# A change to a kernel

A Trainium2 kernel in raw Bass. Each change is traced through the code before it is run; then its result is given, and at the end why.

## The inputs

From the reference program:

~~~python
kernel_name = 'mk_sandwich_d1_jaxref_r8_9dc564'
~~~

The reference program's inputs, by name, type and shape:

~~~text
L0_attn_x: float32 [8, 256, 128]
L0_attn_W_qkv: float32 [128, 384]
L0_attn_b_qkv: float32 [384]
L0_attn_W_out: float32 [128, 128]
L0_attn_b_out: float32 [128]
L0_attn_rel_bias: float32 [257, 16]
L0_ffn_w1_w: float32 [512, 128]
L0_ffn_w1_s: float32 [512]
L0_ffn_w2_w: float32 [512, 128]
L0_ffn_w2_s: float32 [512]
L0_ffn_h1_w: float32 [512, 512]
L0_ffn_h1_s: float32 [512]
L0_ffn_h2_w: float32 [512, 512]
L0_ffn_h2_s: float32 [512]
L0_ffn_w3_w: float32 [128, 512]
L0_ffn_w3_s: float32 [128]
~~~

## The kernel

This version passes the check below. Parts that the changes do not touch are left out, as marked.

~~~python
import concourse.bass as bass
from concourse import mybir
from contextlib import ExitStack
F32 = mybir.dt.float32
F32R = mybir.dt.float32r
I32 = mybir.dt.int32
AX = mybir.AxisListType
ALU = mybir.AluOpType
ACT = mybir.ActivationFunctionType
B, S, D = 8, 256, 128
H, DK = 16, 8
HID = 512
P = 128
EPS = 1e-5
TOK = B * S
NT = TOK // P
TPB = S // P
MAX_REL = 128
REL = 2 * MAX_REL + 1
WIN = P + S
EXT = WIN + P - 1
CH = 512
NCH = TOK // CH
TPC = CH // P
NK = HID // P
PAIRS = H // 2
GROUPS = H // 4
HALF = H // 2
PARTS = 4
KROWS = PARTS * DK
VC = DK + 1
PADS = 128
PRING = 4
W1, W2, W_H1, W_H2, W3 = 0, HID, 2 * HID, 2 * HID + NK * HID, 2 * HID + 2 * NK * HID
WCOLS = W3 + NK * D
WPIECE = 512
def windows(ap, start, step, count, width):
    return bass.AP(tensor=ap.tensor, offset=ap.offset + start, ap=[list(ap.ap[0]), [step, count], [1, width]])
def reverse(ap):
    n = ap.shape[-1]
    return bass.AP(tensor=ap.tensor, offset=ap.offset + n - 1, ap=[list(ap.ap[0]), [-1, n]])
def reverse_rows(ap):
    (row, m), (_, n) = ap.ap[1], ap.ap[2]
    return bass.AP(tensor=ap.tensor, offset=ap.offset + n - 1, ap=[list(ap.ap[0]), [row, m], [-1, n]])
def twice(ap):
    return bass.AP(tensor=ap.tensor, offset=ap.offset, ap=[list(ap.ap[0]), [0, 2], list(ap.ap[1])])
def build(nc, x, wq, wk, wv, bq, bk, bv, wo, bo, ext, ext_max, w1, s1, w2, s2, h1, h1s, h2, h2s, w3, w3s,
          ident_in, out):
    ctx = ExitStack()
    with ctx:
        def sb(name, shape, dt=F32):
            return ctx.enter_context(nc.sbuf_tensor(name, shape, dt))
        def sem(name):
            return ctx.enter_context(nc.semaphore(name))
# ... lines 55 to 70 left out
        z_parts = sb("z_parts", [P, 2, TOK], F32R)
        w_hi = sb("w_hi", [P, WCOLS], F32R)
# ... lines 73 to 83 left out
        g_parts = room[:, 0:2 * NK * TOK].rearrange("p (a k n) -> p a k n", a=2, k=NK)
# ... lines 85 to 105 left out
        w_lo = big[:, 0:WCOLS]
# ... lines 107 to 109 left out
        hs = sb("hs", [P, 4, NK])
        w3s_sb = sb("w3s_sb", [P, 1])
        act_f = ring[:, 0:2 * NK * CH].rearrange("p (a k n) -> p a k n", a=2, k=NK)
        gate = sb("gate", [P, 2, CH])
        y3T = y_and_z[:, 0:CH]
        x_norm = (xn, y_and_z[:, :].rearrange("p (t d) -> p t d", t=TPC))
        st = [ctx.enter_context(nc.psum_tensor(f"st{i}", [P, 2, 2 * S], F32)) for i in range(2)]
        ms = [ctx.enter_context(nc.psum_tensor(f"ms{i}", [P, 2, S], F32)) for i in range(2)]
        pv = ctx.enter_context(nc.psum_tensor("pv", [P, 512], F32))
        misc = ctx.enter_context(nc.psum_tensor("misc", [P, 512], F32))
        bank = [st[0][:, 0, :], st[0][:, 1, :], st[1][:, 0, :], st[1][:, 1, :],
                ms[0][:, :, :].rearrange("p a n -> p (a n)"), ms[1][:, :, :].rearrange("p a n -> p (a n)"),
                pv[:, :], misc[:, :]]
        TBANK, QBANK, KBANK = (0, 4), (1, 5), (2, 7)
        HBANK = ((0, 1, 2, 3), (4, 5, 6, 3))
        q_dram = nc.dram_tensor("q_parts", (2, P, TOK), F32, kind="Internal").ap()
        k_dram = nc.dram_tensor("k_parts", (3, P, TOK), F32, kind="Internal").ap()
# ... lines 127 to 132 left out
        ffn_w_in = [sem(f"ffn_w_in{i}") for i in range(5)]
# ... lines 134 to 157 left out
        ms_read = sem("ms_read")
# ... lines 159 to 163 left out
        oT_set = sem("oT_set")
# ... lines 165 to 169 left out
        y_read = sem("y_read")
# ... lines 171 to 175 left out
        z_hi_set = sem("z_hi_set")
        z_lo_set = sem("z_lo_set")
        w_hi_set = sem("w_hi_set")
        w_lo_set = sem("w_lo_set")
# ... lines 180 to 183 left out
        up_ready = sem("up_ready")
        silu_done = sem("silu_done")
        gate_set = sem("gate_set")
        g_hi_set = sem("g_hi_set")
        g_lo_pool = sem("g_lo_pool")
        g_lo_dve = sem("g_lo_dve")
# ... lines 190 to 205 left out
        def layer_parts(c, i, k):
            if i == 0:
                return a1_parts[:, 0, k, :], a1_parts[:, 1, k, :]
            tok = bass.ds(c * CH, CH)
            return g_parts[:, 0, k, tok], g_parts[:, 1, k, tok]
        ROW_DMAS = PARTS
        PARTS_OUT = 5 * 16
        def load_table(eng, g):
            eng.dma_start(bias_raw[g][:, :, :],
                          bass.AP(tensor=ext.tensor, offset=4 * g * EXT,
                                  ap=[[1, P], [EXT, 4], [1, WIN]])).then_inc(raw_in[g % 2], 16)
        scale = float(1.0 / DK ** 0.5)
        def matrix_of(piece):
            return sum(piece * WPIECE >= at for at in (W2, W_H1, W_H2, W3))
        WPIECES = WCOLS // WPIECE
        PIECES_AT = ((), (0, 1), (), (2,), (3, 4), (5,), (6, 7), (8, 9, 10))
        @block.sync
        def _(sp):
            xv = x.rearrange("(t p) d -> p t d", p=P)
            for c, (dst, src) in enumerate(((ident, ident_in), (wq_sb, wq), (wk_sb, wk), (wv_sb, wv))):
                sp.dma_start(xs[:, c * TPC:(c + 1) * TPC, :], xv[:, c * TPC:(c + 1) * TPC, :]).then_inc(x_in[c], 16)
                sp.dma_start(dst[:, :], src).then_inc(qkv_w_in, 16)
            def load_bias_max(half):
                sp.dma_start(bias_max[:, HALF * half:HALF * (half + 1), :],
                             bass.AP(tensor=ext_max.tensor, offset=HALF * half * EXT,
                                     ap=[[1, P], [EXT, HALF], [1, WIN]])).then_inc(max_bias_in[half], 16)
            load_bias_max(0)
            def store_parts(c):
                tok = slice(c * CH, (c + 1) * CH)
                sp.wait_ge(qk_hi_set, c * 2 + 2)
                sp.dma_start(q_dram[0, :, tok], qk_hi[c][:, 0, :].bitcast(F32)).then_inc(parts_out[c > 0], 16)
                for plane in (0, 2):
                    sp.dma_start(k_dram[plane, :, tok], qk_hi[c][:, 1, :].bitcast(F32)).then_inc(parts_out[c > 0], 16)
                sp.wait_ge(qk_lo_set, c * 2 + 2)
                sp.dma_start(q_dram[1, :, tok], qk_lo[c][:, 0, :].bitcast(F32)).then_inc(parts_out[c > 0], 16)
                sp.dma_start(k_dram[1, :, tok], qk_lo[c][:, 1, :].bitcast(F32)).then_inc(parts_out[c > 0], 16)
            def load_rows(b, par, half):
                for c in range(0, PARTS, 2):
                    r = 2 * 32 * half + DK * c
                    for rows, dram, part in ((q_rows, q_dram, 0), (k_rows, k_dram, c // 2)):
                        src = bass.AP(tensor=dram.tensor, offset=(part * P + half * HALF) * TOK + b * S,
                                      ap=[[H * TOK, 2 * DK], [TOK, HALF], [1, S]])
                        sp.dma_start(rows[r:r + 2 * DK, par, :, :].bitcast(F32), src).then_inc(rows_in[half][par], 16)
            def load_mrow(b, par, half):
                sp.wait_ge(mrow_set, b * 2 + 1 + half)
                r = 64 * half + KROWS
                sp.dma_start(q_rows[r:r + 1, par, :, :].bitcast(F32), mrow[:, half, :].bitcast(F32)).then_inc(mrow_in[half], 16)
            store_parts(0)
            sp.wait_ge(parts_out[0], PARTS_OUT)
            for half in range(2):
                load_rows(0, 0, half)
            load_bias_max(1)
            sp.wait_ge(table_lo_set, 1)
            load_table(sp, 2)
            for half in range(2):
                load_rows(1, 1, half)
            sp.wait_ge(qk_hi_set, NCH * 2)
            sp.wait_ge(qk_lo_set, NCH * 2)
            load_table(sp, 3)
            load_mrow(0, 0, 0)
            for c in range(1, NCH):
                store_parts(c)
            sp.wait_ge(parts_out[1], (NCH - 1) * PARTS_OUT)
            def batch(b, par, more=True, ahead=True):
                load_mrow(b, par, 1)
                if ahead:
                    sp.wait_ge(st_ready, b * PAIRS + PAIRS // 2)
                    load_rows(b + 2, par, 0)
                if more:
                    load_mrow(b + 1, 1 - par, 0)
                if ahead:
                    sp.wait_ge(st_ready, b * PAIRS + PAIRS)
                    load_rows(b + 2, par, 1)
            with sp.Fori(0, (B - 2) // 2) as i:
                batch(i * 2, 0)
                batch(i * 2 + 1, 1)
            batch(B - 2, 0, ahead=False)
            batch(B - 1, 1, more=False, ahead=False)
            ov = out.rearrange("(t p) d -> p t d", p=P)
            for i, (dst, src) in enumerate(((hs[:, 0, :], s1), (hs[:, 1, :], s2), (hs[:, 2, :], h1s), (hs[:, 3, :], h2s),
                                              (w3s_sb[:, :], w3s))):
                sp.dma_start(dst, src).then_inc(scales_in, 16)
            sp.wait_ge(ms_read, B * 2 * PAIRS)
            for i, (at, src) in enumerate(((W1, w1), (W2, w2), (W_H1, h1), (W_H2, h2), (W3, w3))):
                sp.dma_start(w_lo[:, at:at + src.shape[-1]], src).then_inc(ffn_w_in[i], 16)
            with sp.Fori(0, NCH) as c:
                sp.wait_ge(out_set, c + 1)
                sp.dma_start(ov[:, bass.ds(c * TPC, TPC), :], xs[:, bass.ds(c * TPC, TPC), :]).then_inc(out_done, 16)
            sp.wait_ge(out_done, NCH * 16)
        @block.gpsimd
        def _(pool):
            nc.gpsimd.memset(mhalf[:, :], -0.5).then_inc(const_set, 1)
            pool.wait_ge(const_set, 1)
            def inv_std(n, width, at=0):
                pool.wait_ge(var_set, n)
                nc.gpsimd.tensor_tensor(rstd[:, at:at + width], mv[:, at:at + width, 1], mhalf[:, 0:width],
                                        ALU.pow).then_inc(rstd_set, 1)
            for c in range(NCH):
                inv_std(c + 1, TPC, c * TPC)
                if c == 0:
                    nc.gpsimd.memset(vx[:, :, :, DK:VC], 1.0).then_inc(const_set, 1)
            pool.wait_ge(rstd_set, NCH)
            nc.gpsimd.memset(k_rows[KROWS:KROWS + 1, :, :, :].bitcast(F32), 1.0).then_inc(ones_set, 1)
            pool.wait_ge(ones_set, 1)
            r = 64 + KROWS
            nc.gpsimd.memset(k_rows[r:r + 1, :, :, :].bitcast(F32), 1.0).then_inc(ones_set, 1)
            pool.wait_ge(ones_set, 2)
            for g in range(GROUPS):
                pool.wait_ge(table_hi_set, g + 1)
                nc.gpsimd.tensor_tensor(table[:, 1, 4 * g:4 * g + 4, :], reverse_rows(bias_raw[g][:, :, :]),
                                        table[:, 0, 4 * g:4 * g + 4, :].bitcast(F32),
                                        ALU.subtract).then_inc(table_lo_set, 1)
            pool.wait_ge(v_set, NCH)
            def keep_near(b, par):
                nc.gpsimd.tensor_copy(v_near[:, par, :, :, :],
                                      vx[:, bass.ds(b * TPB, TPB), :, :]).then_inc(v_near_set, 1)
            keep_near(0, 0)
            keep_near(1, 1)
            def batch(b, par):
                pool.wait_ge(pv_ready, b * GROUPS + GROUPS)
                keep_near(b + 2, par)
                inv_std(b * 2 + NCH + 1, TPB)
                inv_std(b * 2 + NCH + 2, TPB)
            with pool.Fori(0, (B - 2) // 2) as i:
                batch(i * 2, 0)
                batch(i * 2 + 1, 1)
            for b in (B - 2, B - 1):
                inv_std(b * 2 + NCH + 1, TPB)
                inv_std(b * 2 + NCH + 2, TPB)
            with pool.Fori(0, NCH) as c:
                for k in range(0, NK, 2):
                    pool.wait_ge(g_hi_set, c * NK + (k + 1))
                    tok = bass.ds(c * CH, CH)
                    nc.gpsimd.tensor_tensor(g_parts[:, 1, k, tok], act_f[:, 0, k, :],
                                            g_parts[:, 0, k, tok].bitcast(F32), ALU.subtract).then_inc(g_lo_pool, 1)
            with pool.Fori(0, NCH) as c:
                inv_std(c + NCH + 2 * B + 1, TPC)
        @block.vector
        def _(dve):
            nc.vector.memset(pv[:, :], 0.0).then_inc(psum_zeroed, 1)
            held = [0]
            def hold(semaphore, value):
                dve.wait_ge(semaphore, value)
                if not isinstance(value, int):
                    held[0] += 1
                    nc.vector.memset(pad[0:1, held[0] % PADS:held[0] % PADS + 1], 0.0)
            def moments(src, tiles, base, at=0):
                for t in range(tiles):
                    last = nc.vector.bn_stats(stats[:, t, :], src(t))
                last.then_inc(dve_order, 1)
                hold(dve_order, base + 1)
                for t in range(tiles):
                    last = nc.vector.bn_aggr(mv[:, at + t, :], stats[:, t, :])
                last.then_inc(dve_order, 1)
                dve.wait_ge(dve_order, base + 2)
                var = mv[:, at:at + tiles, 1]
                nc.vector.tensor_scalar(var, var, EPS, None, ALU.add).then_inc(var_set, 1)
            def normalize(dst, src, t, at=0):
                return nc.vector.tensor_scalar(dst, src, mv[:, at + t, 0:1], rstd[:, at + t:at + t + 1],
                                               ALU.subtract, ALU.mult)
            def x_moments(c):
                dve.wait_ge(x_in[c], 16)
                moments(lambda t: xs[:, c * TPC + t, :], TPC, c * 2, c * TPC)
            def x_normalize(c):
                dve.wait_ge(rstd_set, c + 1)
                if c >= 2:
                    dve.wait_ge(xnT_ready, c - 1)
                for t in range(TPC):
                    last = normalize(x_norm[c % 2][:, t, :], xs[:, c * TPC + t, :], t, c * TPC)
                last.then_inc(xn_set, 1)
# ... lines 376 to 380 left out
            dve.wait_ge(qkv_w_in, 112)
            nc.vector.tensor_scalar(bq_sb[:, 0:1], bq_sb[:, 0:1], scale, None, ALU.mult).then_inc(bq_scaled, 1)
            x_moments(3)
            nc.vector.tensor_copy(identr[:, :], ident[:, :]).then_inc(identr_set, 1)
            for c in range(NCH):
                if c + 2 < NCH:
# ... lines 387 to 398 left out
            def maxima(b, s):
                for it in range(TPB):
                    hold(ms_ready, b * (2 * PAIRS) + (2 * s + it + 1))
                    for k in range(2):
                        h = 2 * s + k
                        col = P - it * P
                        last = nc.vector.tensor_tensor_reduce(
                            out=ms[it][:, k, :], in0=ms[it][:, k, :], in1=reverse(bias_max[:, h, WIN - S - col:WIN - col]), scale=1.0,
                            scalar=-3.4e38, op0=ALU.add, op1=ALU.max, accum_out=mx[:, it, h:h + 1])
                    last.then_inc(ms_read, 1)
            base = 2 * NCH
            def weigh(b, it):
                dve.wait_ge(o_ready, b * TPB + it + 1)
                heads = misc[:, :].rearrange("p (h c) -> p h c", h=H)
                n = b * 6 + base + 1 + it
                nc.vector.reciprocal(rsum[:, :], heads[:, :, DK]).then_inc(dve_order, 1)
                dve.wait_ge(dve_order, n)
                nc.vector.tensor_tensor(
                    on[:, it, :].rearrange("p (h d) -> p h d", h=H), heads[:, :, 0:DK],
                    rsum[:, :].rearrange("p (h o) -> p h o", o=1).broadcast_to((P, H, DK)),
                    ALU.mult).then_inc(on_set, 1)
            dve.wait_ge(out_w_in, 32)
            def attn_moments(b):
                dve.wait_ge(y_ready, b + 1)
                nc.vector.tensor_tensor(y[:, :, :], misc[:, 0:TPB * D].rearrange("p (t d) -> p t d", t=TPB),
                                        bo_bc[:, :].rearrange("p (o d) -> p o d", o=1).broadcast_to((P, TPB, D)),
                                        ALU.add).then_inc(y_read, 1)
                hold(y_read, b + 1)
                moments(lambda t: y[:, t, :], TPB, b * 6 + base + 2)
            def residual(b, tile):
                dve.wait_ge(rstd_set, b * 2 + NCH + 1)
                for t in range(TPB):
                    last = normalize(y[:, t, :], y[:, t, :], t)
                last.then_inc(y_norm, 1)
                dve.wait_ge(y_norm, b + 1)
                xb = xs[:, bass.ds(b * TPB, TPB), :] if not isinstance(b, int) else xs[:, TPB * b:TPB * b + TPB, :]
                nc.vector.tensor_tensor(xb, xb, y[:, :, :], ALU.add).then_inc(x1_set, 1)
                hold(x1_set, b + 1)
                moments(lambda t: xs[:, bass.ds(b * TPB + t, 1), :].rearrange("p o d -> p (o d)"), TPB,
                        b * 6 + base + 4)
            def second_norm(b):
                dve.wait_ge(rstd_set, b * 2 + NCH + 2)
                if not (isinstance(b, int) and b == 0):
                    dve.wait_ge(zT_ready, b)
                for t in range(TPB):
                    last = normalize(z[:, t, :], xs[:, bass.ds(b * TPB + t, 1), :].rearrange("p o d -> p (o d)"), t)
                last.then_inc(z_set, 1)
            def z_low(b):
                dve.wait_ge(z_hi_set, b + 1)
                tok = bass.ds(b * S, S)
                nc.vector.tensor_tensor(z_parts[:, 1, tok], misc[:, 0:S], z_parts[:, 0, tok].bitcast(F32),
                                        ALU.subtract).then_inc(z_lo_set, 1)
            def weights_low(piece):
                cols = slice(piece * WPIECE, (piece + 1) * WPIECE)
                dve.wait_ge(w_hi_set, piece + 1)
                nc.vector.tensor_tensor(w_lo[:, cols], w_lo[:, cols], w_hi[:, cols].bitcast(F32),
                                        ALU.subtract).then_inc(w_lo_set, 1)
                dve.wait_ge(w_lo_set, piece + 1)
                nc.vector.tensor_reduce(w_low_max[:, piece:piece + 1], w_lo[:, cols], AX.X, ALU.max,
                                        apply_absolute_value=True).then_inc(w_low_max_set, 1)
            for s in range(PAIRS):
                dve.wait_ge(max_bias_in[s // (PAIRS // 2)], 16)
                maxima(0, s)
            def batch(b, par, post=True, more=True):
                for s in range(PAIRS):
                    if not more:
                        for piece in PIECES_AT[s]:
                            weights_low(piece)
                    if post:
                        if s in (2, 3):
                            weigh(b - 1, s - 2)
                        if s == 5:
                            attn_moments(b - 1)
                        if s == 6:
                            residual(b - 1, None)
                    if more:
                        maxima(b + 1, s)
                    if post and s == 6:
                        second_norm(b - 1)
                    if post and s == 7:
                        z_low(b - 1)
            batch(0, 0, post=False)
            with dve.Fori(0, (B - 2) // 2) as i:
                batch(i * 2 + 1, 1)
                batch(i * 2 + 2, 0)
            batch(B - 1, 1, more=False)
            dve.wait_ge(w_low_max_set, WPIECES)
            nc.vector.tensor_reduce(w_low_top[:, :], w_low_max[:, :], AX.X, ALU.max).then_inc(w_low_top_set, 1)
            weigh(B - 1, 0)
            weigh(B - 1, 1)
            attn_moments(B - 1)
            residual(B - 1, None)
            second_norm(B - 1)
            z_low(B - 1)
            dve.wait_ge(w_low_row, 1)
            nc.vector.tensor_reduce(w_low_any[:, :], bank[0][0:1, 0:P], AX.X, ALU.max).then_inc(w_low_any_set, 1)
            dve.wait_ge(scales_in, 80)
            def gates(c, first=False):
                def low(k):
                    dve.wait_ge(g_hi_set, c * NK + (k + 1))
                    tok = bass.ds(c * CH, CH)
                    nc.vector.tensor_tensor(g_parts[:, 1, k, tok], act_f[:, 0, k, :],
                                            g_parts[:, 0, k, tok].bitcast(F32), ALU.subtract).then_inc(g_lo_dve, 1)
                for k in range(NK):
                    dve.wait_ge(silu_done, c * NK + (k + 1))
                    if not first:
                        if k % 2 == 0:
                            dve.wait_ge(g_lo_pool, c * (NK // 2) + (k // 2 - NK // 2 + 1))
                        else:
                            hold(g_lo_dve, c * (NK // 2) + (k // 2 - NK // 2 + 1))
                    nc.vector.scalar_tensor_tensor(
                        out=act_f[:, 0, k, :], in0=bank[2 * k + 1], scalar=hs[:, 1, k:k + 1],
                        in1=gate[:, k % 2, :], op0=ALU.mult, op1=ALU.mult).then_inc(gate_set, 1)
                    if k == 2:
                        low(1)
                low(3)
            gates(0, first=True)
            with dve.Fori(1, NCH) as c:
                gates(c)
            base3 = base + 6 * B
            def layer_low(c, i):
                for k in range(NK):
                    dve.wait_ge((a1_hi_set, a2_hi_set)[i], c * NK + (k + 1))
                    hi, lo = layer_parts(c, i, k)
                    nc.vector.tensor_tensor(lo, act_f[:, i, k, :], hi.bitcast(F32),
                                            ALU.subtract).then_inc((a1_lo_set, a2_lo_set)[i], 1)
            def last_norm(c):
                dve.wait_ge(y3_set, c + 1)
                moments(lambda t: xn[:, t, :], TPC, c * 2 + base3)
                dve.wait_ge(rstd_set, c + (NCH + 2 * B + 1))
                for t in range(TPC):
                    last = normalize(xn[:, t, :], xn[:, t, :], t)
                last.then_inc(y3_norm, 1)
                dve.wait_ge(y3_norm, c + 1)
                xc = xs[:, bass.ds(c * TPC, TPC), :]
                nc.vector.tensor_tensor(xc, xc, xn[:, :, :], ALU.add).then_inc(out_set, 1)
            layer_low(0, 0)
            layer_low(0, 1)
# ... lines 537 to 542 left out
        def _(act):
            for dst, src in ((bq_sb[:, 0:1], bq), (bq_sb[:, 1:2], bk), (bv_bc, bv.broadcast_to((P, D)))):
                act.dma_start(dst[:, :], src).then_inc(qkv_w_in, 16)
            for dst, src in ((wo_sb, wo), (bo_bc, bo.broadcast_to((P, D)))):
                act.dma_start(dst[:, :], src).then_inc(out_w_in, 16)
            act.wait_ge(qkv_w_in, 112)
            for g in range(2):
                load_table(act, g)
            def keep_xT(c):
                act.wait_ge(xnT_ready, c + 1)
                if c > 0:
                    act.wait_ge(v_ready, c)
                nc.scalar.copy(xT[:, :], bank[TBANK[c % 2]]).then_inc(xT_set, 1)
            def table_high(g):
                act.wait_ge(raw_in[g % 2], 16 * (g // 2 + 1))
                nc.scalar.copy(table[:, 0, 4 * g:4 * g + 4, :], reverse_rows(bias_raw[g][:, :, :])).then_inc(table_hi_set, 1)
            keep_xT(0)
            act.wait_ge(bq_scaled, 1)
            for c in range(NCH):
                if c >= 2:
                    act.wait_ge(qk_lo_set, (c - 1) * 2)
                for i, (ready, banks) in enumerate(((q_ready, QBANK), (k_ready, KBANK))):
                    act.wait_ge(ready, c + 1)
                    nc.scalar.activation(qk_f[:, c % 2, i, :], bank[banks[c % 2]], ACT.Identity,
                                         bias=bq_sb[:, i:i + 1], scale=scale if i == 0 else 1.0).then_inc(qk_f_set, 1)
                if c + 1 < NCH:
                    keep_xT(c + 1)
                for i in range(2):
                    act.wait_ge(qk_f_set, c * 2 + (i + 1))
                    nc.scalar.copy(qk_hi[c][:, i, :], qk_f[:, c % 2, i, :]).then_inc(qk_hi_set, 1)
                if c < 2:
                    table_high(c)
            for g in (2, 3):
                table_high(g)
            def minus_max(b, half):
                act.wait_ge(mT_ready, b * 2 + 1 + half)
                if not (isinstance(b, int) and b == 0):
                    act.wait_ge(mrow_in[half], b * 16)
                nc.scalar.mul(mrow[:, half, :], misc[0:HALF, 0:S], -1.0).then_inc(mrow_set, 1)
            def probabilities(b, s, first=False):
                act.wait_ge(st_ready, b * PAIRS + (s + 1))
                if not (first and s < PRING):
                    act.wait_ge(pv_ready, b * GROUPS + ((s - PRING) // 2 + 1))
                nc.scalar.activation(probs[:, s % PRING, :, :, :].rearrange("p k j n -> p (k j n)"),
                                     st[s % 2][:, :, :].rearrange("p k n -> p (k n)"), ACT.Exp).then_inc(exp_done, 1)
            def keep_weighted(b, par, g):
                act.wait_ge(pv_ready, b * GROUPS + (g + 1))
                nc.scalar.copy(oT[:, par, g, :], pv[:, 0:S]).then_inc(oT_set, 1)
            def keep_onT(b):
                act.wait_ge(onT_ready, b + 1)
                nc.scalar.copy(onT[:, :], misc[:, 0:S]).then_inc(onT_set, 1)
            def keep_zT(b):
                act.wait_ge(zT_ready, b + 1)
                nc.scalar.copy(z_parts[:, 0, bass.ds(b * S, S)], misc[:, 0:S]).then_inc(z_hi_set, 1)
            def weights_high(piece):
                act.wait_ge(ffn_w_in[matrix_of(piece)], 16)
                cols = slice(piece * WPIECE, (piece + 1) * WPIECE)
                nc.scalar.copy(w_hi[:, cols], w_lo[:, cols]).then_inc(w_hi_set, 1)
            minus_max(0, 0)
            act.wait_ge(table_lo_set, GROUPS - 1)
            def batch(b, par, first=False, more=True):
                for s in range(PAIRS):
                    if s == 1:
                        minus_max(b, 1)
                    if s == 4 and not first:
                        keep_onT(b - 1)
                    if s == 6 and more:
                        minus_max(b + 1, 0)
                    if not more:
                        for piece in PIECES_AT[s]:
                            weights_high(piece)
                    if s == 7 and not first:
                        keep_zT(b - 1)
                    probabilities(b, s, first)
                    if s == 0 and not first:
                        keep_weighted(b - 1, 1 - par, GROUPS - 1)
                    if first and s == 2:
                        act.wait_ge(table_lo_set, GROUPS)
                    if s >= 2 and s % 2 == 0:
                        keep_weighted(b, par, s // 2 - 1)
            batch(0, 0, first=True)
            with act.Fori(0, (B - 2) // 2) as i:
                batch(i * 2 + 1, 1)
                batch(i * 2 + 2, 0)
            batch(B - 1, 1, more=False)
            keep_weighted(B - 1, 1, GROUPS - 1)
            keep_onT(B - 1)
            keep_zT(B - 1)
            act.wait_ge(scales_in, 80)
            def gates(c, first=False):
                def high(k):
                    act.wait_ge(gate_set, c * NK + (k + 1))
                    nc.scalar.copy(g_parts[:, 0, k, bass.ds(c * CH, CH)], act_f[:, 0, k, :]).then_inc(g_hi_set, 1)
                for k in range(NK):
                    act.wait_ge(up_ready, c * NK + (k + 1))
                    if not (first and k < 2):
                        act.wait_ge(gate_set, c * NK + (k - 1))
                    nc.scalar.activation(gate[:, k % 2, :], bank[2 * k], ACT.Silu,
                                         scale=hs[:, 0, k:k + 1]).then_inc(silu_done, 1)
                    if k > 0:
                        high(k - 1)
                high(NK - 1)
            gates(0, first=True)
            with act.Fori(1, NCH) as c:
                gates(c)
            def layer(c, i, first=False):
                ready, done, hi_set, lo_set = ((a1_ready, a1_set, a1_hi_set, a1_lo_set),
                                               (a2_ready, a2_set, a2_hi_set, a2_lo_set))[i]
                for k in range(NK):
                    act.wait_ge(ready, c * NK + (k + 1))
                    if not first:
                        act.wait_ge(lo_set, c * NK + (k - NK + 1))
                    nc.scalar.activation(act_f[:, i, k, :], bank[HBANK[i][k]], ACT.Gelu,
                                         scale=hs[:, 2 + i, k:k + 1]).then_inc(done, 1)
                    act.wait_ge(done, c * NK + (k + 1))
                    nc.scalar.copy(layer_parts(c, i, k)[0], act_f[:, i, k, :]).then_inc(hi_set, 1)
            def keep_y3T(c):
                act.wait_ge(y3_ready, c + 1)
                nc.scalar.mul(y3T[:, :], bank[7], w3s_sb[:, 0:1]).then_inc(y3T_set, 1)
            def keep_y3(c, first=False):
                act.wait_ge(y3_back, c + 1)
                if not first:
                    act.wait_ge(out_set, c)
                nc.scalar.copy(xn[:, :, :].rearrange("p t d -> p (t d)"), bank[7]).then_inc(y3_set, 1)
            act.wait_ge(g_lo_pool, NCH * NK // 2)
            act.wait_ge(g_lo_dve, NCH * NK // 2)
            layer(0, 0, first=True)
            layer(0, 1, first=True)
# ... lines 671 to 682 left out
        def _(pe):
            mm = nc.tensor.matmul
            pe.wait_ge(qkv_w_in, 112)
            def x_T(c):
                pe.wait_ge(xn_set, c + 1)
                if c >= 2:
                    pe.wait_ge(xT_set, c - 1)
                for t in range(TPC):
                    last = nc.tensor.transpose(bank[TBANK[c % 2]][:, t * P:(t + 1) * P], x_norm[c % 2][:, t, :],
                                               ident[:, :])
                last.then_inc(xnT_ready, 1)
# ... lines 694 to 708 left out
            def rows(r, par, h, extra):
                r0 = 64 * (h // HALF)
                return r[r0:r0 + KROWS + extra, par, h % HALF, :]
# ... lines 712 to 722 left out
            def maxima_T(b, half):
                pe.wait_ge(ms_read, b * (2 * PAIRS) + PAIRS * (half + 1))
                for it in range(TPB):
                    last = mm(misc[0:HALF, it * P:(it + 1) * P], mx[:, it, half * HALF:(half + 1) * HALF],
                              ident[:, :], start=True, stop=True)
                last.then_inc(mT_ready, 1)
# ... lines 729 to 745 left out
            def weighted(b, par, g, first=False):
                pe.wait_ge(exp_done, b * PAIRS + (2 * g + 2))
                if g == 0:
                    pe.wait_ge(v_near_set, b + 1)
                if not (first and g == 0):
                    pe.wait_ge(oT_set, b * GROUPS + g)
                for j, jt in enumerate((1, 0)):
                    for r in range(4):
                        h = 4 * g + r
                        last = mm(pv[32 * r:32 * r + VC, 0:S], v_near[:, par, jt, h, :],
                                  probs[:, (2 * g + r // 2) % PRING, r % 2, j, :], start=(j == 0), stop=(j == 1))
                last.then_inc(pv_ready, 1)
            def back(b, par, it):
                if it == 0:
                    pe.wait_ge(oT_set, b * GROUPS + GROUPS)
                else:
                    pe.wait_ge(on_set, b * TPB + it)
                for g in range(GROUPS):
                    last = nc.tensor.transpose(misc[:, g * P:(g + 1) * P], oT[:, par, g, it * P:(it + 1) * P],
                                               ident[:, :])
                last.then_inc(o_ready, 1)
            def heads_T(b):
                pe.wait_ge(on_set, b * TPB + TPB)
                for it in range(TPB):
                    last = nc.tensor.transpose(misc[:, it * P:(it + 1) * P], on[:, it, :], ident[:, :])
                last.then_inc(onT_ready, 1)
            def project(b):
                pe.wait_ge(onT_set, b + 1)
                for it in range(TPB):
                    last = mm(misc[:, it * P:(it + 1) * P], onT[:, it * P:(it + 1) * P], wo_sb[:, :],
                              start=True, stop=True)
                last.then_inc(y_ready, 1)
            def norm_T(b):
                pe.wait_ge(z_set, b + 1)
                for it in range(TPB):
                    last = nc.tensor.transpose(misc[:, it * P:(it + 1) * P], z[:, it, :], ident[:, :])
                last.then_inc(zT_ready, 1)
# ... lines 783 to 792 left out
            def batch(b, par, first=False, more=True):
                for s in range(PAIRS):
                    if more:
                        max_scores(b + 1, 1 - par, s)
                    if s == 1:
                        if not more:
                            pe.wait_ge(z_lo_set, b - 1)
                        if first:
                            pe.wait_ge(mrow_set, 1)
                        else:
                            pe.wait_ge(oT_set, b * GROUPS)
                        maxima_T(b, 1)
                    if s == 7 and not first:
                        if more:
                            pe.wait_ge(mrow_set, b * 2 + 3)
                        else:
                            pe.wait_ge(y_read, b)
                        norm_T(b - 1)
                    scores(b, par, s, first)
                    if s == 0 and not first:
                        weighted(b - 1, 1 - par, GROUPS - 1)
                    if s >= 2 and s % 2 == 0:
                        weighted(b, par, s // 2 - 1, first)
                    if s == 1 and not first:
                        pe.wait_ge(mrow_set, b * 2 + 2)
                        back(b - 1, 1 - par, 0)
                    if s == 2 and not first:
                        back(b - 1, 1 - par, 1)
                    if s == 3 and not first:
                        heads_T(b - 1)
                    if s == 4 and not first:
                        project(b - 1)
                    if s == 5 and more:
                        if first:
                            pe.wait_ge(mrow_set, 2)
                        else:
                            pe.wait_ge(y_read, b)
                        maxima_T(b + 1, 0)
            batch(0, 0, first=True)
            with pe.Fori(0, (B - 2) // 2) as i:
                batch(i * 2 + 1, 1)
                batch(i * 2 + 2, 0)
            batch(B - 1, 1, more=False)
            weighted(B - 1, 1, GROUPS - 1)
            pe.wait_ge(z_lo_set, B - 1)
            back(B - 1, 1, 0)
            back(B - 1, 1, 1)
            heads_T(B - 1)
            project(B - 1)
            pe.wait_ge(y_read, B)
            norm_T(B - 1)
            pe.wait_ge(w_low_top_set, 1)
            pe.wait_ge(exp_done, B * PAIRS)
            mm(bank[0][0:1, 0:P], w_low_top[:, :], ident[:, :], start=True, stop=True).then_inc(w_low_row, 1)
            def product(o, weight, x, exact, first=True, last=True):
                hi, lo = x
                w = w_hi[:, weight]
                mm(o, w, hi, start=first, stop=False)
                done = mm(o, w, lo, start=False, stop=last and exact)
                if not exact:
                    mm(o, w_lo[:, weight], hi.bitcast(F32), start=False, stop=False)
                    done = mm(o, w_lo[:, weight], lo.bitcast(F32), start=False, stop=last)
                return done
            def columns(at, j, k, width):
                return slice(at + j * width + k * P, at + j * width + (k + 1) * P)
            def gates(c, exact, first=False):
                zc = [z_parts[:, a, bass.ds(c * CH, CH)] for a in range(2)]
                for k in range(NK):
                    if not first:
                        pe.wait_ge(gate_set, c * NK + (k - NK + 1))
                    product(bank[2 * k], columns(W1, 0, k, HID), zc, exact)
                    product(bank[2 * k + 1], columns(W2, 0, k, HID), zc, exact).then_inc(up_ready, 1)
            def layer1(c, exact, first=False):
                for k in range(NK):
                    if not first:
                        if k < 3:
                            pe.wait_ge(a1_set, c * NK + (k - NK + 1))
                        else:
                            pe.wait_ge(a2_set, c * NK)
                    for j in range(NK):
                        last = product(bank[HBANK[0][k]], columns(W_H1, j, k, HID), layer_parts(c, 1, j), exact,
                                       first=(j == 0), last=(j == NK - 1))
                    last.then_inc(a1_ready, 1)
            def layer2(c, exact, first=False):
                for k in range(NK):
                    if not first and k < 3:
                        pe.wait_ge(a2_set, c * NK + (k - NK + 1))
                    for j in range(NK):
                        if k == 0:
                            pe.wait_ge(a1_lo_set, c * NK + (j + 1))
                        last = product(bank[HBANK[1][k]], columns(W_H2, j, k, HID), layer_parts(c, 0, j), exact,
                                       first=(j == 0), last=(j == NK - 1))
                    last.then_inc(a2_ready, 1)
            def layer3(c, exact, first=False):
                if not first:
                    pe.wait_ge(y3_set, c)
                for j in range(NK):
                    pe.wait_ge(a2_lo_set, c * NK + (j + 1))
                    last = product(bank[7], columns(W3, j, 0, D), layer_parts(c, 1, j), exact,
                                       first=(j == 0), last=(j == NK - 1))
                last.then_inc(y3_ready, 1)
            def tokens_back(c):
                pe.wait_ge(y3T_set, c + 1)
                for t in range(TPC):
                    last = nc.tensor.transpose(bank[7][:, t * P:(t + 1) * P], y3T[:, t * P:(t + 1) * P], ident[:, :])
                last.then_inc(y3_back, 1)
            def ffn(exact):
                gates(0, exact, first=True)
                with pe.Fori(1, NCH) as c:
                    gates(c, exact)
                pe.wait_ge(gate_set, NCH * NK)
                pe.wait_ge(g_hi_set, NCH * NK)
                pe.wait_ge(g_lo_pool, NCH * NK // 2)
                pe.wait_ge(g_lo_dve, NCH * NK // 2)
                layer1(0, exact, first=True)
                layer2(0, exact, first=True)
                layer1(1, exact)
                layer3(0, exact, first=True)
                layer2(1, exact)
                tokens_back(0)
                with pe.Fori(2, NCH) as c:
                    layer1(c, exact)
                    layer3(c - 1, exact)
                    layer2(c, exact)
                    tokens_back(c - 1)
                layer3(NCH - 1, exact)
                tokens_back(NCH - 1)
            pe.wait_ge(w_hi_set, WPIECES)
            pe.wait_ge(ms_read, B * 2 * PAIRS)
            pe.wait_ge(oT_set, B * GROUPS)
            pe.wait_ge(z_hi_set, B)
            pe.wait_ge(z_lo_set, B)
            pe.wait_ge(w_low_any_set, 1)
            some_low = pe.value_load(w_low_any[0:1, 0:1].bitcast(I32))
            with pe.If(some_low != 0):
                ffn(exact=False)
            with pe.Else():
                ffn(exact=True)
    return nc
def kernel(**inputs):
    import numpy as np
# ... lines 934 to 950 left out
        "w1": a["ffn_w1_w"].T, "s1": tiles(a["ffn_w1_s"]), "w2": a["ffn_w2_w"].T, "s2": tiles(a["ffn_w2_s"]),
        "h1": weights(a["ffn_h1_w"]), "h1s": tiles(a["ffn_h1_s"]),
        "h2": weights(a["ffn_h2_w"]), "h2s": tiles(a["ffn_h2_s"]),
# ... lines 954 to 958 left out
    args = [nc.dram_tensor(k, v.shape, mybir.dt.from_np(v.dtype), kind="ExternalInput").ap() for k, v in arrays.items()]
    out = nc.dram_tensor("out", (TOK, D), F32, kind="ExternalOutput").ap()
# ... lines 961 to 964 left out
~~~

## The check

Each version is built for the chip and then run in the instruction-level simulator with its race detector on. The run must end, and the outputs must be finite and agree with the reference within bounds. A version can fail by a data race, a semaphore race, a deadlock, NaN or inf, wrong values, a read of memory that it has not written, or a refusal by the build. The simulator fills memory that was never written with NaN and refuses most reads of bytes that still belong to an earlier tile.

## Change 1, to the kernel above

~~~diff
--- before.py
+++ after.py
@@ -218,7 +218,9 @@
         def matrix_of(piece):
             return sum(piece * WPIECE >= at for at in (W2, W_H1, W_H2, W3))
         WPIECES = WCOLS // WPIECE
-        PIECES_AT = ((), (0, 1), (), (2,), (3, 4), (5,), (6, 7), (8, 9, 10))
+        HIGH_AT = ((0, 1), (2,), (3,), (4, 5), (6,), (7,), (8, 9), (10,))
+        LOW_AT = ((), (0, 1), (2,), (3,), (4, 5), (6,), (7,), (8,))
+        GBANK = ((0, 1), (2, 3), (4, 5), (6, 1))
         @block.sync
         def _(sp):
             xv = x.rearrange("(t p) d -> p t d", p=P)
@@ -280,14 +282,20 @@
                 batch(i * 2, 0)
                 batch(i * 2 + 1, 1)
             batch(B - 2, 0, ahead=False)
+            matrices = ((W1, w1), (W2, w2), (W_H1, h1), (W_H2, h2), (W3, w3))
+            def load_weights(which):
+                for i in which:
+                    at, src = matrices[i]
+                    sp.dma_start(w_lo[:, at:at + src.shape[-1]], src).then_inc(ffn_w_in[i], 16)
+            sp.wait_ge(ms_read, (B - 1) * 2 * PAIRS + PAIRS)
+            load_weights((0, 1, 2))
             batch(B - 1, 1, more=False, ahead=False)
             ov = out.rearrange("(t p) d -> p t d", p=P)
             for i, (dst, src) in enumerate(((hs[:, 0, :], s1), (hs[:, 1, :], s2), (hs[:, 2, :], h1s), (hs[:, 3, :], h2s),
                                               (w3s_sb[:, :], w3s))):
                 sp.dma_start(dst, src).then_inc(scales_in, 16)
             sp.wait_ge(ms_read, B * 2 * PAIRS)
-            for i, (at, src) in enumerate(((W1, w1), (W2, w2), (W_H1, h1), (W_H2, h2), (W3, w3))):
-                sp.dma_start(w_lo[:, at:at + src.shape[-1]], src).then_inc(ffn_w_in[i], 16)
+            load_weights((3, 4))
             with sp.Fori(0, NCH) as c:
                 sp.wait_ge(out_set, c + 1)
                 sp.dma_start(ov[:, bass.ds(c * TPC, TPC), :], xs[:, bass.ds(c * TPC, TPC), :]).then_inc(out_done, 16)
@@ -329,15 +337,29 @@
             with pool.Fori(0, (B - 2) // 2) as i:
                 batch(i * 2, 0)
                 batch(i * 2 + 1, 1)
-            for b in (B - 2, B - 1):
-                inv_std(b * 2 + NCH + 1, TPB)
-                inv_std(b * 2 + NCH + 2, TPB)
-            with pool.Fori(0, NCH) as c:
+            def weights_low(pieces):
+                for piece in pieces:
+                    cols = slice(piece * WPIECE, (piece + 1) * WPIECE)
+                    pool.wait_ge(w_hi_set, piece + 1)
+                    nc.gpsimd.tensor_tensor(w_lo[:, cols], w_lo[:, cols], w_hi[:, cols].bitcast(F32),
+                                            ALU.subtract).then_inc(w_lo_set, 1)
+            def gate_low(c):
                 for k in range(0, NK, 2):
                     pool.wait_ge(g_hi_set, c * NK + (k + 1))
-                    tok = bass.ds(c * CH, CH)
+                    tok = slice(c * CH, (c + 1) * CH)
                     nc.gpsimd.tensor_tensor(g_parts[:, 1, k, tok], act_f[:, 0, k, :],
                                             g_parts[:, 0, k, tok].bitcast(F32), ALU.subtract).then_inc(g_lo_pool, 1)
+            weights_low(range(0, 6))
+            inv_std((B - 2) * 2 + NCH + 1, TPB)
+            weights_low(range(6, 8))
+            inv_std((B - 2) * 2 + NCH + 2, TPB)
+            weights_low(range(8, WPIECES))
+            gate_low(0)
+            gate_low(1)
+            inv_std((B - 1) * 2 + NCH + 1, TPB)
+            inv_std((B - 1) * 2 + NCH + 2, TPB)
+            gate_low(2)
+            gate_low(3)
             with pool.Fori(0, NCH) as c:
                 inv_std(c + NCH + 2 * B + 1, TPC)
         @block.vector
@@ -450,9 +472,6 @@
                                         ALU.subtract).then_inc(z_lo_set, 1)
             def weights_low(piece):
                 cols = slice(piece * WPIECE, (piece + 1) * WPIECE)
-                dve.wait_ge(w_hi_set, piece + 1)
-                nc.vector.tensor_tensor(w_lo[:, cols], w_lo[:, cols], w_hi[:, cols].bitcast(F32),
-                                        ALU.subtract).then_inc(w_lo_set, 1)
                 dve.wait_ge(w_lo_set, piece + 1)
                 nc.vector.tensor_reduce(w_low_max[:, piece:piece + 1], w_lo[:, cols], AX.X, ALU.max,
                                         apply_absolute_value=True).then_inc(w_low_max_set, 1)
@@ -462,7 +481,7 @@
             def batch(b, par, post=True, more=True):
                 for s in range(PAIRS):
                     if not more:
-                        for piece in PIECES_AT[s]:
+                        for piece in LOW_AT[s]:
                             weights_low(piece)
                     if post:
                         if s in (2, 3):
@@ -482,39 +501,39 @@
                 batch(i * 2 + 1, 1)
                 batch(i * 2 + 2, 0)
             batch(B - 1, 1, more=False)
+            for piece in range(LOW_AT[-1][-1] + 1, WPIECES):
+                weights_low(piece)
             dve.wait_ge(w_low_max_set, WPIECES)
             nc.vector.tensor_reduce(w_low_top[:, :], w_low_max[:, :], AX.X, ALU.max).then_inc(w_low_top_set, 1)
             weigh(B - 1, 0)
-            weigh(B - 1, 1)
-            attn_moments(B - 1)
-            residual(B - 1, None)
-            second_norm(B - 1)
-            z_low(B - 1)
             dve.wait_ge(w_low_row, 1)
             nc.vector.tensor_reduce(w_low_any[:, :], bank[0][0:1, 0:P], AX.X, ALU.max).then_inc(w_low_any_set, 1)
+            weigh(B - 1, 1)
             dve.wait_ge(scales_in, 80)
-            def gates(c, first=False):
+            def gates(c):
                 def low(k):
                     dve.wait_ge(g_hi_set, c * NK + (k + 1))
-                    tok = bass.ds(c * CH, CH)
+                    tok = slice(c * CH, (c + 1) * CH)
                     nc.vector.tensor_tensor(g_parts[:, 1, k, tok], act_f[:, 0, k, :],
                                             g_parts[:, 0, k, tok].bitcast(F32), ALU.subtract).then_inc(g_lo_dve, 1)
                 for k in range(NK):
                     dve.wait_ge(silu_done, c * NK + (k + 1))
-                    if not first:
-                        if k % 2 == 0:
-                            dve.wait_ge(g_lo_pool, c * (NK // 2) + (k // 2 - NK // 2 + 1))
-                        else:
-                            hold(g_lo_dve, c * (NK // 2) + (k // 2 - NK // 2 + 1))
+                    if c > 0:
+                        dve.wait_ge((g_lo_pool, g_lo_dve)[k % 2], (c - 1) * (NK // 2) + k // 2 + 1)
                     nc.vector.scalar_tensor_tensor(
-                        out=act_f[:, 0, k, :], in0=bank[2 * k + 1], scalar=hs[:, 1, k:k + 1],
+                        out=act_f[:, 0, k, :], in0=bank[GBANK[k][1]], scalar=hs[:, 1, k:k + 1],
                         in1=gate[:, k % 2, :], op0=ALU.mult, op1=ALU.mult).then_inc(gate_set, 1)
                     if k == 2:
                         low(1)
                 low(3)
-            gates(0, first=True)
-            with dve.Fori(1, NCH) as c:
-                gates(c)
+            gates(0)
+            gates(1)
+            attn_moments(B - 1)
+            residual(B - 1, None)
+            gates(2)
+            second_norm(B - 1)
+            z_low(B - 1)
+            gates(3)
             base3 = base + 6 * B
             def layer_low(c, i):
                 for k in range(NK):
@@ -609,7 +628,7 @@
                     if s == 6 and more:
                         minus_max(b + 1, 0)
                     if not more:
-                        for piece in PIECES_AT[s]:
+                        for piece in HIGH_AT[s]:
                             weights_high(piece)
                     if s == 7 and not first:
                         keep_zT(b - 1)
@@ -626,25 +645,26 @@
                 batch(i * 2 + 2, 0)
             batch(B - 1, 1, more=False)
             keep_weighted(B - 1, 1, GROUPS - 1)
-            keep_onT(B - 1)
-            keep_zT(B - 1)
             act.wait_ge(scales_in, 80)
-            def gates(c, first=False):
+            def gates(c):
                 def high(k):
                     act.wait_ge(gate_set, c * NK + (k + 1))
-                    nc.scalar.copy(g_parts[:, 0, k, bass.ds(c * CH, CH)], act_f[:, 0, k, :]).then_inc(g_hi_set, 1)
+                    nc.scalar.copy(g_parts[:, 0, k, c * CH:(c + 1) * CH], act_f[:, 0, k, :]).then_inc(g_hi_set, 1)
                 for k in range(NK):
                     act.wait_ge(up_ready, c * NK + (k + 1))
-                    if not (first and k < 2):
+                    if c * NK + k >= 2:
                         act.wait_ge(gate_set, c * NK + (k - 1))
-                    nc.scalar.activation(gate[:, k % 2, :], bank[2 * k], ACT.Silu,
+                    nc.scalar.activation(gate[:, k % 2, :], bank[GBANK[k][0]], ACT.Silu,
                                          scale=hs[:, 0, k:k + 1]).then_inc(silu_done, 1)
                     if k > 0:
                         high(k - 1)
                 high(NK - 1)
-            gates(0, first=True)
-            with act.Fori(1, NCH) as c:
-                gates(c)
+            gates(0)
+            keep_onT(B - 1)
+            gates(1)
+            gates(2)
+            keep_zT(B - 1)
+            gates(3)
             def layer(c, i, first=False):
                 ready, done, hi_set, lo_set = ((a1_ready, a1_set, a1_hi_set, a1_lo_set),
                                                (a2_ready, a2_set, a2_hi_set, a2_lo_set))[i]
@@ -836,14 +856,10 @@
             weighted(B - 1, 1, GROUPS - 1)
             pe.wait_ge(z_lo_set, B - 1)
             back(B - 1, 1, 0)
-            back(B - 1, 1, 1)
-            heads_T(B - 1)
-            project(B - 1)
-            pe.wait_ge(y_read, B)
-            norm_T(B - 1)
             pe.wait_ge(w_low_top_set, 1)
             pe.wait_ge(exp_done, B * PAIRS)
             mm(bank[0][0:1, 0:P], w_low_top[:, :], ident[:, :], start=True, stop=True).then_inc(w_low_row, 1)
+            back(B - 1, 1, 1)
             def product(o, weight, x, exact, first=True, last=True):
                 hi, lo = x
                 w = w_hi[:, weight]
@@ -855,14 +871,21 @@
                 return done
             def columns(at, j, k, width):
                 return slice(at + j * width + k * P, at + j * width + (k + 1) * P)
-            def gates(c, exact, first=False):
-                zc = [z_parts[:, a, bass.ds(c * CH, CH)] for a in range(2)]
+            def gates(c, exact):
+                zc = [z_parts[:, a, c * CH:(c + 1) * CH] for a in range(2)]
                 for k in range(NK):
-                    if not first:
-                        pe.wait_ge(gate_set, c * NK + (k - NK + 1))
-                    product(bank[2 * k], columns(W1, 0, k, HID), zc, exact)
-                    product(bank[2 * k + 1], columns(W2, 0, k, HID), zc, exact).then_inc(up_ready, 1)
+                    if c > 0:
+                        pe.wait_ge(gate_set, (c - 1) * NK + k + 1)
+                    product(bank[GBANK[k][0]], columns(W1, 0, k, HID), zc, exact)
+                    if k == 0 and c > 0:
+                        pe.wait_ge(gate_set, c * NK)
+                    if k == NK - 1:
+                        pe.wait_ge(gate_set, c * NK + 1)
+                    product(bank[GBANK[k][1]], columns(W2, 0, k, HID), zc, exact).then_inc(up_ready, 1)
             def layer1(c, exact, first=False):
+                pe.wait_ge(g_hi_set, c * NK + NK)
+                pe.wait_ge(g_lo_pool, c * (NK // 2) + NK // 2)
+                pe.wait_ge(g_lo_dve, c * (NK // 2) + NK // 2)
                 for k in range(NK):
                     if not first:
                         if k < 3:
@@ -897,13 +920,17 @@
                     last = nc.tensor.transpose(bank[7][:, t * P:(t + 1) * P], y3T[:, t * P:(t + 1) * P], ident[:, :])
                 last.then_inc(y3_back, 1)
             def ffn(exact):
-                gates(0, exact, first=True)
-                with pe.Fori(1, NCH) as c:
-                    gates(c, exact)
+                gates(0, exact)
+                heads_T(B - 1)
+                gates(1, exact)
+                project(B - 1)
+                gates(2, exact)
+                pe.wait_ge(y_read, B)
+                norm_T(B - 1)
+                pe.wait_ge(z_hi_set, B)
+                pe.wait_ge(z_lo_set, B)
+                gates(3, exact)
                 pe.wait_ge(gate_set, NCH * NK)
-                pe.wait_ge(g_hi_set, NCH * NK)
-                pe.wait_ge(g_lo_pool, NCH * NK // 2)
-                pe.wait_ge(g_lo_dve, NCH * NK // 2)
                 layer1(0, exact, first=True)
                 layer2(0, exact, first=True)
                 layer1(1, exact)
@@ -918,10 +945,7 @@
                 layer3(NCH - 1, exact)
                 tokens_back(NCH - 1)
             pe.wait_ge(w_hi_set, WPIECES)
-            pe.wait_ge(ms_read, B * 2 * PAIRS)
-            pe.wait_ge(oT_set, B * GROUPS)
-            pe.wait_ge(z_hi_set, B)
-            pe.wait_ge(z_lo_set, B)
+            pe.wait_ge(w_lo_set, WPIECES)
             pe.wait_ge(w_low_any_set, 1)
             some_low = pe.value_load(w_low_any[0:1, 0:1].bitcast(I32))
             with pe.If(some_low != 0):
~~~

### Trace

1. Hunks in order.
- Constants: `PIECES_AT` becomes `HIGH_AT` and `LOW_AT`; `GBANK` is new.
- sync: w1, w2, h1 load into `w_lo` after `ms_read` 120, before `batch(B - 1)`; h2 and w3 load after `ms_read` 128.
- gpsimd: the `w_lo` subtraction moves here and increments `w_lo_set`. It is interleaved with two `inv_std` calls; `gate_low(0..3)` follows, with two more between.
- vector: `weights_low` keeps only the reduce. `batch` uses `LOW_AT`, with a tail for pieces 9 and 10. `w_low_any` moves up, and the last batch's norms go between the gates.
- scalar: `HIGH_AT`; `keep_onT` and `keep_zT` go between the gates; banks come from `GBANK`.
- tensor: the flag matmul moves before `back(.., 1)`. The gates are unrolled with new `gate_set` waits, `layer1` waits per chunk, the last batch's transposes go inside `ffn`, and a `w_lo_set` wait is added.

2. Early load. Does the DMA overwrite a bias table still in use? The pieces end at W_H1 + 2048 = 1024 + 2048 = 3072 columns. Half of `bias_max` is 8 heads × 384 = 3072 columns. `ms_read` 7·16 + 8 = 120 follows `maxima(7, 3)`, whose heads are 6 and 7, so heads 0 to 7 are finished. The later maxima read heads 8 to 15. If `big` holds the table from column 0, the regions are disjoint; the declaration of `big` is among lines left out. The remaining matrices wait for 7·16 + 16 = 128, the end of all maxima.

3. Does the sync queue reach these loads? `batch(6)` needs `mrow_set` 14 and 15. Value 15 comes from `minus_max(7, 0)`, at s = 6 of scalar batch 6, which needs `maxima_T(7, 0)` and so `ms_read` 120. The new wait is therefore already met. `batch(7)` then needs `mrow_set` 16, from `minus_max(7, 1)` at s = 1. That lies behind pieces 0 and 1, whose loads were issued earlier. It closes.

4. Scalar pieces in batch 7. `matrix_of` gives piece 0 → 0, piece 1 → 1, pieces 2 to 5 → 2, pieces 6 to 9 → 3, piece 10 → 4. `HIGH_AT` brings `w_hi_set` to 2, 3, 4, 6, 7, 8, 10, 11 after s = 0..7. Pieces 0 to 5 need only the early loads, and piece 6 (s = 4) comes after `mrow_set` 16. No cycle here.

5. New gpsimd operands: `w_lo` and `w_hi` are SBUF fp32 views and the op is a two-input subtract. The Trainium skill's GPSIMD page rules out PSUM for this engine, and no operand is in PSUM. Each piece waits for `w_hi_set` piece + 1, so the scalar copy has read it before the in-place write. Legal and ordered.

6. Now the gpsimd order against the vector order in batch 7. gpsimd, after its loop (b = 0..5), has:
 - `weights_low(range(0, 6))`, taking `w_lo_set` to 6;
 - `inv_std((B - 2) * 2 + NCH + 1, TPB)`, which is `pool.wait_ge(var_set, 17)`, since 6·2 + 4 + 1 = 17;
 - `weights_low(range(6, 8))`, taking `w_lo_set` to 7 and 8.
 
 `weights_low` on gpsimd is now the only place that increments `w_lo_set`; the vector increment was deleted.

7. `var_set` is incremented once per `moments` call. The four `x_moments` give 4. Each batch gives one from `attn_moments` and one from `residual`. After batch 5 the value is 4 + 12 = 16, matching the last gpsimd loop wait, 5·2 + 4 + 2 = 16. Value 17 comes from `attn_moments(6)`.

8. Vector, `batch(B - 1, 1, more=False)`, b = 7, post true:
 - s = 0: `LOW_AT[0]` is empty.
 - s = 1: pieces 0, 1, waits 1 and 2.
 - s = 2: piece 2, wait 3, then `weigh(6, 0)`.
 - s = 3: piece 3, wait 4, then `weigh(6, 1)`.
 - s = 4: pieces 4, 5, waits 5 and 6, which gpsimd supplies once `w_hi_set` is 6.
 - s = 5: `for piece in LOW_AT[s]` comes first. `LOW_AT[5]` is `(6,)`, so `dve.wait_ge(w_lo_set, 7)`. Only after it stands `if s == 5: attn_moments(b - 1)`.

9. Can `w_lo_set` reach 7 at that point? gpsimd has made 6 increments and stands at `var_set` 17. The seventeenth `var_set` increment is inside `attn_moments(6)`, behind the vector wait for 7. Each engine waits for something later in the other's stream.

10. Could the count be off by one? `LOW_AT` has eight entries: (), (0,1), (2,), (3,), (4,5), (6,), (7,), (8,). Index 5 is (6,). `range(0, 6)` stops at piece 5. Could another engine raise `var_set`? It is incremented in `moments` only, and the hidden vector lines belong to the start-up phase, whose total is fixed by the wait of 16 in step 7. Could the queue pass the wait? A `wait_ge` on the vector stream blocks the later instructions of that stream, and gpsimd likewise. In the old code the vector engine did its own subtraction, so no such edge existed. The cycle holds on every schedule.

11. Remaining places, briefly. `GBANK[3][1]` = 1 is shared with k = 0. For k = 3 the wait `gate_set` c·4 + 1 frees it. For k = 0 of c > 0 the wait c·4 covers the earlier chunk's k = 3. Banks 2 to 6 and bank 0 wait for (c - 1)·4 + k + 1, for example 1 for c = 1, k = 0. Bank 7 stays with `misc`, which the interleaved `heads_T`, `project` and `norm_T` use.

12. `gates(2)` reads tokens 1024 to 1535, batches 4 and 5. `gates(3)` needs batches 6 and 7 and follows `z_hi_set` and `z_lo_set` 8. The `g_lo_pool` wait for c = 1, k = 0 is 1, and for c = 3, k = 2 it is 2·2 + 2 = 6; `gate_low` order on gpsimd supplies both. Whether `g_parts` overlaps anything still used by batch 7's tail rests on `room`, in left-out lines. All of this is reached only after vector batch 7 ends.

13. Weighing: the early DMA in step 2 is guarded by matching halves as far as printed. The cycle in steps 6 to 10 is certain and precedes all gate work. The forecast is a hang in the last batch, with vector waiting for `w_lo_set` 7 and gpsimd for `var_set` 17.

Verdict before the run: it deadlocks (chance of passing: 3 in 100).

### Result

The version deadlocked.

~~~text
DeadlockException: Deadlock detected!
simulate(): machine quiescent with 30 timeline(s) still parked — deadlock:
  core 0 I-1026: parked on SemWait { wait: SyncWait { sync_type: semaphore, id: 166, ant_name: Some("w_lo_set"), wait_mode: sem_ge_imm, wait_value: Some(7), wait_reg: None }, receive_overhead_ns: 7 }
  core 0 I-1669: parked on SemWait { wait: SyncWait { sync_type: semaphore, id: 162, ant_name: Some("zT_ready"), wait_mode: sem_ge_imm, wait_value: Some(7), wait_reg: None }, receive_overhead_ns: 8 }
  core 0 I-2908: parked on SemWait { wait: SyncWait { sync_type: semaphore, id: 157, ant_name: Some("y_read"), wait_mode: sem_ge_imm, wait_value: Some(7), wait_reg: None }, receive_overhead_ns: 12 }
[cut]
~~~

## Trying a fix

Step 9 found this: I-1026, parked on `w_lo_set` 7, is vector's reduce of piece 6, which blocks the seventeenth `var_set`; the `zT_ready` 7 and `y_read` 7 waits follow from it. The message is cut. Piece 6 must precede gpsimd's first `inv_std` there.

~~~diff
--- before.py
+++ after.py
@@ -350,7 +350,7 @@
                     nc.gpsimd.tensor_tensor(g_parts[:, 1, k, tok], act_f[:, 0, k, :],
                                             g_parts[:, 0, k, tok].bitcast(F32), ALU.subtract).then_inc(g_lo_pool, 1)
-            weights_low(range(0, 6))
+            weights_low(range(0, 7))
             inv_std((B - 2) * 2 + NCH + 1, TPB)
-            weights_low(range(6, 8))
+            weights_low(range(7, 8))
             inv_std((B - 2) * 2 + NCH + 2, TPB)
             weights_low(range(8, WPIECES))
~~~

Piece 6 needs `w_hi_set` 7, made at scalar s = 4 independently of `var_set` 17. Vector then reaches `attn_moments(6)`; piece 7 follows `inv_std` 17 and precedes `residual(6)`, while piece 8 follows `inv_std` 18. All eleven pieces are still subtracted once, in order. The printed gate waits close too. The main risk is a hidden overlap between `g_parts` in `room` and buffers of the last batch, which likely was allowed for. Chance of passing: 80 in 100.

The patched version passed the check.

The pass confirms that the cycle is gone and that the rest of the change runs clean on the paths executed, not run on a chip. The patch cures the fault. Piece 6 now precedes the first of those `inv_std` calls, an order the vector stream already asked for, so no overlap is given up. By the printed waits, listing piece 6 under s = 6 in `LOW_AT` would also do (not run). The forecast's word on `room` guessed at left-out lines.

## Why change 1 failed

The rule comes from the code: an increment must not stand behind a wait that the engine waiting for it can satisfy only later in its own stream. Before the change the vector engine did its own subtraction and reduced each piece next, so no increment of `w_lo_set` stood in the gpsimd stream, behind its `var_set` waits.

A chip would hang too (not run): the Trainium skill's page on debugging hangs names unsatisfiable semaphore waits as a cause.

The trace in hindsight. The forecast was right, and steps 6 to 9 decided it. The message confirms the vector half by name and value; the gpsimd half rests on the code and on the pass after two ranges changed. One aside in step 10 is inexact: not all left-out vector lines belong to the start-up phase, since lines 537 to 542 close the vector stream. They come after the stuck wait, so the finding stands. Step 2 rested on the unseen layout of `big`, step 12 on that of `room`, and step 10 on left-out vector lines for the count of 16. The patched version keeps the early load, the `GBANK` waits and the interleaved gates and passes, which settles the doubts about the two layouts in the simulator; the deadlock and its cure bear out the count of 16.

To carry over. When work that increments a semaphore moves to another engine and is interleaved there with that engine's own waits, walk both streams slot by slot. Check that each increment a consumer needs stands before any wait that the same consumer satisfies only later.
